# A change to a kernel

A Trainium2 kernel in raw Bass. Each change is traced through the code before it is run; then its result is given, and at the end why.

## The inputs

From the reference program:

~~~python
kernel_name = 'mk_adaln_d1_jaxref_r8_c98aa2'
~~~

The reference program's inputs, by name, type and shape:

~~~text
L0_attn_x: float32 [2, 2048, 128]
L0_attn_a_param: float32 [128]
L0_attn_w_in: float32 [8, 16, 16]
L0_attn_w_a: float32 [8, 16, 16]
L0_ffn_rw1: float32 [128, 512]
L0_ffn_rb1: float32 [512]
L0_ffn_rw2: float32 [512, 8]
L0_ffn_rb2: float32 [8]
L0_ffn_w1: float32 [8, 128, 512]
L0_ffn_b1: float32 [8, 512]
L0_ffn_w2: float32 [8, 512, 128]
L0_ffn_b2: float32 [8, 128]
L0_c: float32 [2, 128]
L0_wmod: float32 [128, 768]
~~~

## The kernel

This version passes the check below. Parts that the changes do not touch are left out, as marked.

~~~python
from contextlib import ExitStack
import concourse.bass as bass
from concourse import mybir
ALU = mybir.AluOpType
ACT = mybir.ActivationFunctionType
AX = mybir.AxisListType
F32 = mybir.dt.float32
BF16 = mybir.dt.bfloat16
F16 = mybir.dt.float16
I32 = mybir.dt.int32
U32 = mybir.dt.uint32
P = 128
EPS = 1e-5
GATE_FLOOR = 0.25
def adaln_block(nc, x, a_param, w_in, w_a, rw1, rb1, rw2, rb2, w1, b1, w2, b2, c, wmod, out):
    B, T, D = x.shape
    NH, HB, _ = w_in.shape
    HID = rw1.shape[1]
    NE = rw2.shape[1]
    TOK = B * T
    NT = TOK // P
    GT = 4
    G = GT * P
    NG = TOK // G
    GPB = NG // B
    HC = HID // P
    TOPK = 2
    HALVES = 2
    SL = HALVES * P
# ... lines 30 to 39 left out
    CLASSES = NG - GPB + 1
    KT = TOK // SL
    NENT = CLASSES * NE
    assert D == P and HC == GT and B == 2 and NG == 8 and EARLY == 9
    x_t = x.rearrange("b (n p) d -> p (b n) d", p=P)
    out_t = out.rearrange("b (n p) d -> p (b n) d", p=P)
    with ExitStack() as ctx:
        def sb(name, shape, dt=F32):
            return ctx.enter_context(nc.sbuf_tensor(name, shape, dt))
# ... lines 49 to 52 left out
        sorted_rows = nc.dram_tensor("sorted_rows", [NE * REG + SL, ROW], F32)
        expert_out = nc.dram_tensor("expert_out", [TOPK * TOK, D], F32)
        xs = sb("xs", [P, NT, D])
        wx_bd = sb("wx_bd", [P, P])
# ... lines 57 to 62 stand in the diff
        NSB = HC + NE * HC
        small = sb("small", [NSA, P])
        smallb = sb("smallb", [NSB, P])
# ... lines 66 to 69 left out
        rb1_s = smallbT[:, 0:HC]
        b1_c = smallbT[:, HC:NSB].rearrange("p (e h) -> p e h", h=HC)
# ... lines 72 to 78 left out
        cbB = sb("cbB", [P, B, D])
        gbB = sb("gbB", [P, B, D])
        gbS = sb("gbS", [P, B, D])
# ... lines 82 to 88 stand in the diff
        ve1 = sb("ve1", [P, NT])
        rs1 = sb("rs1", [P, NT])
# ... lines 91 to 94 left out
        shared = sb("shared", [P, U * SL])
        xn = shared[:, 0:2 * GT * D].rearrange("p (r j d) -> p r j d", r=2, d=D)
        ta = shared[:, 2 * G:4 * G].rearrange("p (r t) -> p r t", r=2)
        wmod_s = shared[:, 4 * G:4 * G + 6 * D]
        csil_b = shared[:, 4 * G + 6 * D:4 * G + 6 * D + B * P].rearrange("p (b t) -> p b t", b=B)
        yo = shared[:, :].rearrange("p (u n d) -> p u n d", u=U, d=D)
        hT = sb("hT", [P, TOK])
        tx = sb("tx", [P, TOK])
# ... lines 103 to 106 left out
        h2T = sb("h2T", [P, 2, G])
        hr = [z[:, 0:HC * G].rearrange("p (h t) -> p h t", h=HC) for z in (av, qv)]
# ... lines 109 to 115 stand in the diff
        mk = sb("mk", [P, 2, TOPK, GT, NE])
# ... lines 117 to 124 stand in the diff
        padr = sb("padr", [P, HALVES, ROW])
        kthr = sb("kthr", [P, NE, KT])
# ... lines 127 to 129 left out
        one = sb("one", [P, NENT])
        level = sb("level", [P, CLASSES + 2, NE])
# ... lines 132 to 162 left out
        hsT = hT[:, 0:2 * HC * SL].rearrange("p (r h t) -> p r h t", r=2, h=HC)
        yb = sb("yb", [P, 2, HALVES, D])
        xT = sb("xT", [P, 2, SL])
        w1_t = sb("w1_t", [P, 2, WE])
        w2_t = sb("w2_t", [P, 2, W2E])
        y01 = [z[:, h * GPB * G + i * TOPK * G:h * GPB * G + (i + 1) * TOPK * G]
               .rearrange("p (k n d) -> p k n d", k=TOPK, d=D)
               for h in range(B) for z in (av, qv) for i in range(GPB // TOPK)]
        bank = [ps(f"bank{i}", [P, 512]) for i in range(8)]
        def sems(*names):
            return [sem(n) for n in names]
        s_x = sems(*(f"s_x{g}" for g in range(NG)))
        s_small, s_smallb, s_turnb, s_colsb, s_csb = sems("s_small", "s_smallb", "s_turnb", "s_colsb", "s_csb")
        s_wmod, s_wc, s_rw, s_w1, s_w2 = sems("s_wmod", "s_wc", "s_rw", "s_w1", "s_w2")
        s_zero, s_ident, s_const, s_wsel, s_wbd, s_turned, s_cols, s_absa, s_ecs, s_esp, s_cs = sems(
            "s_zero", "s_ident", "s_const", "s_wsel", "s_wbd", "s_turned", "s_cols", "s_absa", "s_ecs",
            "s_esp", "s_cs")
        s_modc, s_modb, s_modok, s_softp, s_modrow, s_dve = sems(
            "s_modc", "s_modb", "s_modok", "s_softp", "s_modrow", "s_dve")
# ... lines 182 to 190 stand in the diff
        s_xr = sems(*(f"s_xr{i}" for i in range(U)))
        s_txp, s_xT, s_w1t, s_w2t, s_l1, s_hs, s_l2, s_yb, s_yo, s_fin = sems(
            "s_txp", "s_xT", "s_w1t", "s_w2t", "s_l1", "s_hs", "s_l2", "s_yb", "s_yo", "s_fin")
        s_out = sem("s_out")
        s_sc = sems(*(f"s_sc{i}" for i in range(U)))
        s_y01 = sems(*(f"s_y01_{g}" for g in range(NG)))
        rows_i = rows[:, :, :, :].bitcast(I32)
# ... lines 198 to 207 stand in the diff
            return slice(g * G, (g + 1) * G)
        def tiles(g):
# ... lines 210 to 227 stand in the diff
                input:2 rowsA:0 norm2:0 norm1:5 scan:1 scan:2 resid:1 norm1:6 input:3 scan:3 norm2:1 resid:2
                resid:3 norm2:2 stats1:7 consts:0 top2:0 place:0 norm2:3 input:4 top2:1 scan:4 input:5 place:1
                scan:5 norm1:7 resid:4 resid:5 top2:2 place:2 input:6 norm2:4 norm2:5 top2:3 scan:6 input:7
                scan:7 resid:6 place:3 norm2:6 resid:7 table1:0 w1:0 top2:4 place:4 table1b:0 w2:0 w2:1 w1:1
                xT:0 top2:5 xT:1 norm2:7 place:5 w1:2 w1:3 xT:2 xT:3 top2:6 ad:0 ad:1 place:6 w2:2 w1:4 w2:3
                xT:4 xT:5 w1:5 ad:2 top2:7 place:7 w1:6 xT:6 w2:4 ad:3 table2:0 table3:0 w2:5 ad:4 w1:7 w2:6
                xT:7 ad:5 w1:8 w2:7 xT:8 rowsB:0 ad:6 w1:9 w2:8 xT:9 xT:10 w1:10 ad:7 w1:11 w2:9 xT:11 ad:8
# ... lines 235 to 251 stand in the diff
                send:6 send:7 send:8 rstd2:7 send:9 send:10 send:11 send:12 send:13 send:14 send:15 scat:0
                scat:1 scat:2 scat:3 scat:4 scat:5 scat:6 scat:7 scat:8 scat:9 scat:10 scat:11 scat:12""",
        }
        PLAN = {engine: [(part.split(":")[0], int(part.split(":")[1])) for part in parts.split()]
                for engine, parts in PLAN.items()}
        def run(engine, parts):
            for name, n in PLAN[engine]:
                parts[name](n)
        READ = {"turn_x": s_hT, "turn_y": s_res, "turn_h": s_h2T}
        TURNS = [part for part in PLAN["tensor"] if part[0] in READ]
        DUAL = len([part for part in PLAN["tensor"][:PLAN["tensor"].index(("tx", 0))] if part[0] in READ])
# ... lines 263 to 265 left out
        def turn_bank(name, g):
            return bank[turn_slot(name, g)]
# ... lines 268 to 278 left out
        LASTS = [min(FIRST + ((g + 1) * G * TOPK + NE * (SL - 1)) // SL - EARLY, TILES) - 1 for g in range(NG)]
        LASTS[0:GPB] = [LASTS[GPB - 1]] * GPB
# ... lines 281 to 291 left out
        def _(sp):
            sp.dma_start(xs[:, tiles(0), :], x_t[:, tiles(0), :]).then_inc(s_x[0], 16)
            sp.dma_start(wmod_s, wmod).then_inc(s_wmod, 16)
            for g in range(1, GPB):
# ... lines 296 to 302 stand in the diff
                sp.dma_start(w1_s[:, e * WE:e * WE + HID], w1[e]).then_inc(s_w1, 16)
                sp.dma_start(w2_s[:, e * W2E:e * W2E + HC * D].rearrange("p (c d) -> p c d", c=HC),
                             w2[e].rearrange("(c p) d -> p c d", p=P)).then_inc(s_w2, 16)
            sp.dma_start(w2_s[:, :].rearrange("p (e w) -> p e w", e=NE)[:, :, HC * D:W2E],
                         b2.unsqueeze(0).to_broadcast([P, NE, D])).then_inc(s_w2, 16)
            def padding(row):
                sp.dma_start(sorted_rows[row, :].rearrange("(n p) r -> p n r", p=P),
                             padr[:, :, :]).then_inc(s_pad, 16)
            sp.wait_ge(s_const, 7)
            padding(slice(NE * REG, NE * REG + SL))
            def load(s, u):
                r = sp.value_load(tab[0:1, 0, s:s + 1], min_val=0, max_val=NE * REG)
                if s >= U:
                    sp.wait_ge(s_sc[u], scattered(s - U))
                sp.dma_start(xr[:, u, 0:halves(s), :], sorted_rows[bass.ds(r, halves(s) * P), :]
                             .rearrange("(n p) r -> p n r", p=P)).then_inc(s_xr[u], 16)
            def load_y(g):
                for k in range(TOPK):
                    sp.dma_start(y01[g][:, k, :, :],
                                 expert_out[k * TOK + g * G:k * TOK + (g + 1) * G, :]
                                 .rearrange("(n p) d -> p n d", p=P)).then_inc(s_y01[g], 16)
            sp.wait_ge(s_tab, 1)
            sp.wait_ge(s_disp[0], 16 * TOPK * GPB * GT)
            for s in range(EARLY):
                if s * HALVES * ROW + HALVES * ROW > GPB * G and s * HALVES * ROW <= GPB * G:
                    sp.wait_ge(s_y, NG)
                load(s, s % U)
            sp.wait_ge(s_pads, 1)
            for e in range(NE):
                padding(bass.ds(sp.value_load(pad_i[0:1, e:e + 1], min_val=e * REG, max_val=e * REG + TOK), SL))
            sp.wait_ge(s_tab, 2)
            sp.wait_ge(s_pad, 16 * (NE + 1))
            sp.wait_ge(s_disp[1], 16 * TOPK * GPB * GT)
            for s in range(EARLY, TILES):
                load(s, s % U)
            landed(sp, LASTS[GPB - 1])
            for g in range(GPB):
                load_y(g)
            landed(sp, LASTS[GPB])
            load_y(GPB)
            for g in range(GPB):
                sp.wait_ge(s_fin, g + 1)
                sp.dma_start(out_t[:, tiles(g), :], y01[g][:, 0, :, :]).then_inc(s_out, 16)
            for g in range(GPB + 1, NG):
                if LASTS[g] > LASTS[g - 1]:
                    landed(sp, LASTS[g])
                load_y(g)
        @block.gpsimd
        def _(pool):
# ... lines 352 to 357 stand in the diff
                p.affine_select(out=ident[:, :], in_=ident[:, :], compare_op=ALU.not_equal, fill=1.0,
                                base=0, pattern=[[-1, P]], channel_multiplier=1).then_inc(s_ident, 1)
            def blocks(_):
                pool.wait_ge(s_wc, 32)
                for w_c, w_bd in ((wx_c, wx_bd), (wa_c, wa_bd)):
                    blocks = w_bd[:, :].rearrange("p (h e) -> p h e", h=NH)
                    ins = p.affine_select(out=blocks, in_=w_c[:, :].unsqueeze(1).to_broadcast([P, NH, HB]),
# ... lines 365 to 373 left out
            def rstd1(g):
                pool.wait_ge(s_var1, g + 1)
# ... lines 376 to 386 stand in the diff
                p.iota(iota_i[0:1, 64:64 + EARLY], pattern=[[1, EARLY]], base=0, channel_multiplier=0)
                p.iota(iota_i[0:1, 128:128 + EARLY], pattern=[[SL, EARLY]], base=0, channel_multiplier=0)
                p.iota(iota_i[:, 256:256 + NE * KT], pattern=[[REG, NE], [SL, KT]], base=0,
                       channel_multiplier=0).then_inc(s_const, 1)
                for k in range(TOPK):
# ... lines 392 to 398 stand in the diff
                pool.wait_ge(s_var2, g + 1)
                p.tensor_tensor(rs2[:, tiles(g)], ve2[:, tiles(g)], half_neg[:, :], ALU.pow).then_inc(s_rstd2, 1)
            def dispatch(n):
                pool.wait_ge(s_slot, 2 * n // GT + 1)
                pool.wait_ge(s_dup, 2 * n // GT + 1)
                for t in (2 * n, 2 * n + 1):
                    for k in range(TOPK):
                        p.indirect_dma_start(
                            sorted_rows[:, :], bass.IndirectOffsetOnAxis(ap=sloti[:, k, t:t + 1], axis=0),
                            rows[:, t, k, :], None).then_inc(s_disp[t // (GPB * GT)], 16)
# ... lines 409 to 415 left out
            run("gpsimd", {"ident": identity, "wsel": blocks, "rstd1": rstd1, "const": constants,
                           "rstd2": rstd2, "send": dispatch, "scat": scatter})
# ... lines 418 to 420 left out
        def _(act):
# ... lines 422 to 425 left out
            act.dma_start(smallb[0:HC, :], rb1.rearrange("(h p) -> h p", p=P)).then_inc(s_smallb, 16)
            act.dma_start(smallb[HC:NSB, :], b1.rearrange("e (h p) -> (e h) p", p=P)).then_inc(s_smallb, 16)
# ... lines 428 to 433 left out
            def modulate(g):
# ... lines 435 to 438 left out
                nc.scalar.activation(hT[:, cols(g)], turn_bank("turn_x", g)[:, :], ACT.Identity,
                                     bias=modc[:, 0, b:b + 1], scale=gac[:, 0, b:b + 1]).then_inc(s_hT, 1)
            def gates(g):
# ... lines 442 to 446 left out
                nc.scalar.activation(ta[:, g % 2, :], bank[z + 1][:, :], ACT.Tanh, scale=0.5).then_inc(s_ta, 1)
            def decay(g):
# ... lines 449 to 455 left out
            def one_minus(g):
                act.wait_ge(s_exp, g + 1)
                nc.scalar.activation(qv[:, cols(g)], qv[:, cols(g)], ACT.Relu, bias=gac[:, 2, 0:1],
                                     scale=-0.25).then_inc(s_u, 1)
            def multiplier(g):
                act.wait_ge(s_u, g + 1)
                nc.scalar.activation(qv[:, cols(g)], qv[:, cols(g)], ACT.Sqrt).then_inc(s_m, 1)
            def router_copy(g):
                act.wait_ge(s_h2t, g + 1)
                if g >= 2:
                    act.wait_ge(s_rl1, HC * (g - 1))
                nc.scalar.copy(h2T[:, g % 2, :], turn_bank("turn_h", g)[:, :]).then_inc(s_h2T, 1)
            def duplicate(g):
                act.wait_ge(s_h2, g + 1)
                nc.scalar.copy(rows[:, tiles(g), 1, 0:D], rows[:, tiles(g), 0, 0:D]).then_inc(s_dup, 1)
            def router_silu(n):
                g, h = n // HC, n % HC
                if h == 0 and g == 0:
                    act.wait_ge(s_y, GPB)
                if h == 0 and g >= 2:
                    act.wait_ge(s_lg, g - 1)
# ... lines 477 to 482 stand in the diff
            def hidden(s, u):
                for q in range(2):
# ... lines 485 to 487 left out
                    for h in (2 * q, 2 * q + 1):
                        ins = nc.scalar.activation(
                            hsT[:, s % 2, h, 0:halves(s) * P],
                            bank[4 + q][:, (h % 2) * SL:(h % 2) * SL + halves(s) * P], ACT.Silu, bias=w1_t[:, s % 2, HID + h:HID + h + 1])
                    ins.then_inc(s_hs, 1)
            def scale_y(s, u):
# ... lines 494 to 499 left out
                for n in range(halves(s)):
                    ins = nc.scalar.activation(yo[:, u, n, :], yb[:, s % 2, n, :], ACT.Copy,
# ... lines 502 to 508 stand in the diff
                scale_y(s - 2, (u - 2) % U)
                if s < TILES:
                    hidden(s, u)
            expert_steps(step, TILES + 2)
            for g in range(GPB, NG):
# ... lines 514 to 517 left out
        def _(dve):
            chain = [0]
            def link(ins):
                chain[0] += 1
                ins.then_inc(s_dve, 1)
                dve.wait_ge(s_dve, chain[0])
# ... lines 524 to 544 left out
            def setup(_):
                dve.wait_ge(s_turned, 1)
                v.tensor_copy(smallT[:, :], bank[7][:, 0:NSA]).then_inc(s_cols, 1)
# ... lines 548 to 554 left out
            def spread_c(_):
                dve.wait_ge(s_cs, 1)
                v.tensor_copy(csil_b[:, :, :], csil[:, 0, :].unsqueeze(2).to_broadcast([P, B, P])).then_inc(s_csb, 1)
            def columns_b(_):
                dve.wait_ge(s_turnb, 1)
                v.tensor_copy(smallbT[:, :], bank[7][:, 0:NSB]).then_inc(s_colsb, 1)
# ... lines 561 to 586 left out
            def scan(g):
# ... lines 588 to 597 left out
            def residual(g):
                dve.wait_ge(s_yT, g + 1)
                v.tensor_tensor(xs[:, tiles(g), :], turn_bank("turn_y", g)[:, :].rearrange("p (n d) -> p n d", d=D),
                                xs[:, tiles(g), :], ALU.add).then_inc(s_res, 1)
                dve.wait_ge(s_res, g + 1)
            def ln2_norm(g):
                b = g // GPB
                dve.wait_ge(s_rstd2, g + 1)
# ... lines 606 to 612 left out
                    ins = v.scalar_tensor_tensor(rows[:, t, 0, 0:D], rows[:, t, 0, 0:D], rs2[:, t:t + 1],
                                                 sbB[:, b, :], ALU.mult, ALU.add)
# ... lines 615 to 629 stand in the diff
                link(v.tensor_tensor(m, eid[:, :, :].unsqueeze(1).to_broadcast([P, TOPK, GT, NE]),
                                     bidf[:, :, :].unsqueeze(3).to_broadcast([P, TOPK, GT, NE]), ALU.is_equal))
                link(v.tensor_tensor(mboth[:, g, 1:, :], m[:, 0, :, :], m[:, 1, :, :], ALU.add))
                with nc.allow_low_precision(reason="whole numbers no larger than (NE - 1) * REG / P + NT"):
                    v.tensor_reduce(mboth[:, g + 1, 0, :], mboth[:, g, :, :].rearrange("p j e -> p e j"),
                                    AX.X, ALU.add).then_inc(s_mask, 1)
                dve.wait_ge(s_mask, g + 1)
            def place(g):
# ... lines 638 to 640 left out
                dve.wait_ge(s_pos, g + 1)
# ... lines 642 to 644 left out
                link(ins)
                link(v.tensor_reduce(slotf[:, :, tiles(g)], picked[:, :, :, :], AX.X, ALU.add))
# ... lines 647 to 653 stand in the diff
                    v.tensor_scalar(cbB[:, b, :], m[:, D:2 * D], 1.0, None, ALU.add)
                    v.tensor_scalar(gbS[:, b, :], m[:, 2 * D:3 * D], 0.0, 2.0, ALU.is_ge, ALU.mult)
# ... lines 656 to 662 left out
            def constants(_):
                dve.wait_ge(s_const, 5)
# ... lines 665 to 674 left out
                v.memset(base[:, NENT:NENT + 1], float(4 * NE * REG))
                v.memset(hbase[:, NE:NE + 1], float(4 * NE * REG))
                v.memset(val[:, 1, :], 1.0)
                link(v.memset(valh[:, 1, :], 1.0))
                for k in range(CLASSES - 1):
# ... lines 680 to 685 stand in the diff
                residual(g)
# ... lines 687 to 693 stand in the diff
                link(v.tensor_scalar(val1[:, 0, :], full[0:1, :], -float(SL), float(REG), ALU.mult, ALU.add))
                link(v.tensor_tensor_scan(upto1[:, :], one[:, 0:NE], full[:, :], 0.0, ALU.mult, ALU.add))
                link(v.tensor_tensor(cmpt[:, :, :], tauf[:, :].unsqueeze(2).to_broadcast([1, EARLY, NE]),
                                     upto1[0:1, :].unsqueeze(1).to_broadcast([1, EARLY, NE]), ALU.is_ge))
                link(v.tensor_tensor(cmpu[:, :, :, :],
                                     cmpt[:, :, :].unsqueeze(1).to_broadcast([1, 2, EARLY, NE]),
                                     val1[:, :, :].unsqueeze(2).to_broadcast([1, 2, EARLY, NE]), ALU.mult))
# ... lines 701 to 703 left out
            def entries(_):
                taken = begun[:, 0, :]
                link(v.scalar_tensor_tensor(taken, upto1[:, :], -1.0, full[:, :], ALU.mult, ALU.add))
                link(v.tensor_scalar(taken, taken, float(EARLY), 0.0, ALU.add, ALU.max))
# ... lines 708 to 714 stand in the diff
                v.tensor_scalar(level[:, CLASSES, :], total, -float(P), None, ALU.add)
                link(v.tensor_scalar(level[:, CLASSES + 1, :], total, -float(SL - 1), None, ALU.add))
                link(v.tensor_tensor(cmpk[:, :, :, :],
                                     level[:, :, :].unsqueeze(3).to_broadcast([P, CLASSES + 2, NE, KT]),
                                     kthr[:, :, :].unsqueeze(1).to_broadcast([P, CLASSES + 2, NE, KT]), ALU.is_gt))
# ... lines 720 to 725 left out
                v.tensor_scalar(over[:, 0:1], sofar[:, 0, NE - 1:NE], -float(WHOLE), 0.0, ALU.add, ALU.max)
# ... lines 727 to 731 left out
                link(v.tensor_scalar(over[:, 1:2], sofar[:, 2, NE - 1:NE], float(SMALL), None, ALU.is_gt))
# ... lines 733 to 759 left out
                v.tensor_scalar(found[:, 2:3], found[:, 2:3], float(NE * REG), None, ALU.min).then_inc(s_found, 1)
# ... lines 761 to 768 left out
            def take_x(s, u):
# ... lines 770 to 772 left out
                v.tensor_copy(xT[:, s % 2, 0:halves(s) * P], bank[1][:, 0:halves(s) * P]).then_inc(s_xT, 1)
# ... lines 774 to 822 left out
        def _(pe):
# ... lines 824 to 828 left out
            def small_turn(_):
                pe.wait_ge(s_ident, 1)
                pe.wait_ge(s_small, 32)
                t.transpose(bank[7][:, 0:NSA], small[:, :], ident[0:NSA, 0:NSA]).then_inc(s_turned, 1)
            def biases_turn(_):
                pe.wait_ge(s_cols, 1)
                pe.wait_ge(s_smallb, 32)
                t.transpose(bank[7][:, 0:NSB], smallb[:, :], ident[0:NSB, 0:NSB]).then_inc(s_turnb, 1)
            def modulation(_):
                pe.wait_ge(s_cs, 1)
                pe.wait_ge(s_wmod, 16)
                for i in range(6):
                    ins = t.matmul(bank[6][:, i * B:(i + 1) * B], wmod_s[:, i * D:(i + 1) * D], csil[:, 0, :],
                                   start=True, stop=True)
                ins.then_inc(s_modc, 1)
            def modulation_rows(_):
                pe.wait_ge(s_modok, 1)
                pe.wait_ge(s_csb, 1)
                pe.wait_ge(s_colsb, 1)
# ... lines 848 to 856 stand in the diff
                wait_turn_bank(pe, "turn_x", g)
                transpose_group(turn_bank("turn_x", g), lambda j: xn[:, g % 2, j, :]).then_inc(s_xnT, 1)
            def gate_products(g):
# ... lines 860 to 862 left out
                if g >= 2:
                    pe.wait_ge(s_ta, g - 1 if g < GPB else g)
                z = gate_bank(g)
                t.matmul(bank[z][:, :], wx_bd[:, :], hT[:, cols(g)], start=True, stop=True)
                t.matmul(bank[z + 1][:, :], wa_bd[:, :], hT[:, cols(g)], start=True, stop=True).then_inc(s_z, 1)
            def y_transpose(g):
                pe.wait_ge(s_y, g + 1)
                wait_turn_bank(pe, "turn_y", g)
                transpose_group(turn_bank("turn_y", g),
                                lambda j: yv[:, g * G + j * P:g * G + (j + 1) * P]).then_inc(s_yT, 1)
            def h2_transpose(g):
                pe.wait_ge(s_h2, g + 1)
                wait_turn_bank(pe, "turn_h", g)
                transpose_group(turn_bank("turn_h", g), lambda j: rows[:, g * GT + j, 0, 0:D]).then_inc(s_h2t, 1)
            def router(n):
                g, h = n // HC, n % HC
                if n == 0:
                    pe.wait_ge(s_rw, 48)
                    pe.wait_ge(s_ta, GPB - 1)
                if h == 0:
                    pe.wait_ge(s_h2T, g + 1)
                if n >= 2:
                    pe.wait_ge(s_hr, n - 1)
                t.matmul(bank[2 + n % 2][:, :], rw1_s[:, h * P:(h + 1) * P], h2T[:, g % 2, :],
                         start=True, stop=True).then_inc(s_rl1, 1)
            def logits(g):
# ... lines 889 to 902 stand in the diff
                if g >= 1:
                    pe.wait_ge(s_slot, g)
                t.matmul(rank_bank(g), before[:, :], mboth[:, g, 1:, :].rearrange("p j e -> p (j e)"),
                         start=True, stop=False)
                for i in range(GT):
                    ins = t.matmul(rank_bank(g)[:, i * NE:GT * NE].rearrange("p (j e) -> p j e", e=NE), ones_h[:, :],
                                   mboth[:, g, i, :].unsqueeze(1).to_broadcast([P, GT - i, NE]),
                                   start=False, stop=(i == GT - 1))
# ... lines 911 to 917 stand in the diff
                pe.wait_ge(s_found, 1)
                for k in range(4):
                    ins = t.transpose(bank[6][0:1, k * P:(k + 1) * P], found[:, k:k + 1], ident[:, :])
                ins.then_inc(s_flip, 1)
            def turn_rows(s, u):
                pe.wait_ge(s_xr[u], 16 * (s // U + 1))
                if s == 0:
                    wait_tile_bank(pe, "tx", s)
                else:
                    pe.wait_ge(s_xT, s)
                for n in range(halves(s)):
                    ins = t.transpose(bank[1][:, n * P:(n + 1) * P], xr[:, u, n, 0:D], ident[:, :])
                ins.then_inc(s_txp, 1)
            def layer1(s, u):
# ... lines 932 to 935 left out
                for h in range(HC):
                    if h % 2 == 0 and s >= 1:
                        pe.wait_ge(s_hs, 2 * (s - 1) + h // 2 + 1)
                    ins = t.matmul(bank[4 + h // 2][:, (h % 2) * SL:(h % 2) * SL + halves(s) * P],
                                   w1_t[:, s % 2, h * P:(h + 1) * P], xT[:, s % 2, 0:halves(s) * P],
# ... lines 941 to 943 left out
            def layer2(s, u):
# ... lines 945 to 950 left out
                for n in range(halves(s)):
                    for h in range(HC):
                        ins = t.matmul(bank[7][:, n * D:(n + 1) * D], hsT[:, s % 2, h, n * P:(n + 1) * P],
                                       w2_t[:, s % 2, h * D:(h + 1) * D], start=(h == 0), stop=(h == HC - 1))
# ... lines 955 to 961 stand in the diff
                if s + 1 < TILES:
                    turn_rows(s + 1, (u + 1) % U)
# ... lines 964 to 988 left out
~~~

## The check

Each version is built for the chip and then run in the instruction-level simulator with its race detector on. The run must end, and the outputs must be finite and agree with the reference within bounds. A version can fail by a data race, a semaphore race, a deadlock, NaN or inf, wrong values, a read of memory that it has not written, or a refusal by the build. The simulator fills memory that was never written with NaN and refuses most reads of bytes that still belong to an earlier tile.

## Change 1, to the kernel above

~~~diff
--- before.py
+++ after.py
@@ -57,6 +57,10 @@
         wa_bd = sb("wa_bd", [P, P])
         rw1_s = sb("rw1_s", [P, HID])
         rw2_s = sb("rw2_s", [P, HC, NE])
+        rw2_q = sb("rw2_q", [P, HC, P // HC])
+        rb2_c = sb("rb2_c", [P, 1])
+        fold = sb("fold", [P, NE])
+        lgq = sb("lgq", [P, G])
         w1_s = sb("w1_s", [P, NE * WE])
         w2_s = sb("w2_s", [P, NE * W2E])
         NSA = B + 1
@@ -82,7 +86,6 @@
         ident = sb("ident", [P, P])
         before = sb("before", [P, P], F16)
         ones_h = sb("ones_h", [P, P], F16)
-        ones_row = sb("ones_row", [1, P])
         half_neg = sb("half_neg", [P, GT])
         st1 = sb("st1", [P, NT, 6])
         mv1 = sb("mv1", [P, NT, 2])
@@ -109,7 +112,6 @@
         iota_i = sb("iota_i", [P, 512], I32)
         eid = sb("eid", [P, GT, NE])
         ereg = sb("ereg", [P, NE])
-        lg = sb("lg", [P, GT, NE])
         best = sb("best", [P, GT, 8])
         bidx = sb("bidx", [P, GT, 8], U32)
         bidf = sb("bidf", [P, TOPK, GT])
@@ -117,8 +119,6 @@
         mboth = sb("mboth", [P, NG + 1, 1 + GT, NE], F16)
         dlt = sb("dlt", [P, 2, GT])
         tdl = sb("tdl", [P, 2, GT])
-        rb2_row = sb("rb2_row", [1, NE])
-        rb2_b = sb("rb2_b", [P, NE])
         picked = sb("picked", [P, TOPK, GT, NE])
         slotf = sb("slotf", [P, TOPK, NT])
         sloti = sb("sloti", [P, TOPK, NT], I32)
@@ -182,9 +182,9 @@
         s_var1, s_rstd1, s_xn, s_xnT, s_hT, s_z, s_ta, s_exp, s_u, s_m, s_y, s_yT = sems(
             "s_var1", "s_rstd1", "s_xn", "s_xnT", "s_hT", "s_z", "s_ta", "s_exp", "s_u", "s_m", "s_y", "s_yT")
         s_in = sem("s_in")
-        s_res, s_var2, s_rstd2, s_h2, s_h2t, s_h2T, s_dup, s_rl1, s_hr, s_lg, s_lgc, s_mask, s_pos = sems(
+        s_res, s_var2, s_rstd2, s_h2, s_h2t, s_h2T, s_dup, s_rl1, s_hr, s_lg, s_lgc, s_mask, s_pos, s_lp, s_lgq, s_quart = sems(
             "s_res", "s_var2", "s_rstd2", "s_h2", "s_h2t", "s_h2T", "s_dup", "s_rl1", "s_hr", "s_lg", "s_lgc",
-            "s_mask", "s_pos")
+            "s_mask", "s_pos", "s_lp", "s_lgq", "s_quart")
         s_dlt, s_tdl, s_slot, s_cnt, s_tab, s_pads, s_pad, s_found, s_flip = sems(
             "s_dlt", "s_tdl", "s_slot", "s_cnt", "s_tab", "s_pads", "s_pad", "s_found", "s_flip")
         s_disp = sems("s_disp0", "s_disp1")
@@ -198,10 +198,12 @@
         padr_i = padr[:, :, :].bitcast(I32)
         xr_i = xr.bitcast(I32)
         block = ctx.enter_context(nc.Block())
+        def logit_bank(g):
+            return bank[7 if g < GPB else 6][:, 0:GT * NE]
         def rank_bank(g):
-            return bank[7][:, 0:GT * NE] if g < GPB else bank[6][:, GT * NE:2 * GT * NE]
-        def counted():
-            return bank[6][:, 2 * GT * NE:2 * GT * NE + NENT]
+            return bank[7 if g < GPB else 6][:, GT * NE:2 * GT * NE]
+        def counted(n):
+            return bank[7 - n][:, 2 * GT * NE:2 * GT * NE + (NENT if n else NE)]
         def gate_bank(g):
             return 2 + 2 * (g % 2) if g < GPB else 4
         def cols(g):
@@ -210,18 +212,7 @@
             return slice(g * GT, (g + 1) * GT)
         PLAN = {
             "tensor": """
-                turnc:0 turnb:0 mod:0 turn_x:0 gates:0 modrow:0 turn_x:1 gates:1 turn_x:2 turn_x:3 turn_x:4
-                gates:2 turn_y:0 gates:3 gates:4 turn_x:5 turn_h:0 turn_y:1 turn_y:2 gates:5 router:0 router:1
-                router:2 turn_y:3 router:3 turn_h:1 router:4 router:5 turn_x:6 logits:0 router:6 turn_h:2
-                router:7 router:8 rank:0 router:9 logits:1 router:10 router:11 turn_h:3 rank:1 gates:6
-                turn_y:4 logits:2 turn_y:5 router:12 router:13 turn_x:7 router:14 router:15 rank:2 gates:7
-                logits:3 turn_h:4 turn_h:5 rank:3 router:16 router:17 router:18 turn_y:6 router:19 router:20
-                router:21 turn_y:7 router:22 count:0 logits:4 router:23 turn_h:6 router:24 router:25 rank:4
-                router:26 router:27 logits:5 tx:0 tx:1 l1:0 rank:5 l1:1 tx:2 turn_h:7 l2:0 logits:6 tx:3
-                router:28 router:29 tx:4 l1:2 rank:6 l2:1 router:30 router:31 l1:3 l2:2 tx:5 logits:7 l1:4
-                rank:7 tx:6 l2:3 count:1 flip:0 l1:5 l1:6 l2:4 tx:7 l2:5 tx:8 l1:7 l2:6 l1:8 l2:7 tx:9 tx:10
-                l1:9 tx:11 l2:8 l1:10 l2:9 tx:12 l1:11 l2:10 tx:13 l1:12 l2:11 tx:14 l1:13 l2:12 tx:15 l1:14
-                l2:13 tx:16 l1:15 l2:14""",
+                turnc:0 turnb:0 mod:0 turn_x:0 gates:0 modrow:0 turn_x:1 gates:1 turn_x:2 turn_x:3 turn_x:4 gates:2 turn_y:0 gates:3 gates:4 turn_x:5 turn_h:0 turn_y:1 turn_y:2 gates:5 router:0 router:1 router:2 turn_y:3 router:3 turn_h:1 router:4 router:5 turn_x:6 logits:0 fold:0 router:6 turn_h:2 router:7 router:8 rank:0 router:9 logits:1 fold:1 router:10 router:11 turn_h:3 rank:1 gates:6 turn_y:4 logits:2 fold:2 turn_y:5 router:12 router:13 turn_x:7 router:14 router:15 rank:2 gates:7 logits:3 fold:3 turn_h:4 turn_h:5 rank:3 router:16 router:17 router:18 turn_y:6 router:19 router:20 router:21 turn_y:7 router:22 count:0 logits:4 fold:4 router:23 turn_h:6 router:24 router:25 rank:4 router:26 router:27 logits:5 fold:5 tx:0 tx:1 l1:0 rank:5 l1:1 tx:2 turn_h:7 l2:0 logits:6 fold:6 tx:3 router:28 router:29 tx:4 l1:2 rank:6 l2:1 router:30 router:31 l1:3 l2:2 tx:5 logits:7 fold:7 l1:4 rank:7 tx:6 l2:3 count:1 flip:0 l1:5 l1:6 l2:4 tx:7 l2:5 tx:8 l1:7 l2:6 l1:8 l2:7 tx:9 tx:10 l1:9 tx:11 l2:8 l1:10 l2:9 tx:12 l1:11 l2:10 tx:13 l1:12 l2:11 tx:14 l1:13 l2:12 tx:15 l1:14 l2:13 tx:16 l1:15 l2:14""",
             "vector": """
                 stats1:0 setup:0 stats1:1 setup2:0 norm1:0 soft:0 mods:0 csilb:0 stats1:2 norm1:1 colsb:0
                 norm1:2 stats1:3 stats1:4 stats1:5 norm1:3 norm1:4 input:0 scan:0 stats1:6 input:1 resid:0
@@ -235,17 +226,7 @@
                 ad:9 xT:12 w2:10 w2:11 w1:12 ad:10 xT:13 w1:13 w2:12 ad:11 xT:14 w1:14 w2:13 ad:12 xT:15 w1:15
                 w2:14 ad:13 xT:16 w1:16 w2:15""",
             "scalar": """
-                esp:0 ecs:0 modulate:0 tanh:0 decay:0 modulate:1 clamp:0 mult:0 modulate:2 tanh:1 modulate:3
-                modulate:4 tanh:2 decay:1 decay:2 tanh:3 clamp:1 clamp:2 decay:3 mult:1 clamp:3 mult:2 mult:3
-                modulate:5 copy:0 tanh:4 tanh:5 silu:0 silu:1 dup:0 dup:1 silu:2 silu:3 copy:1 decay:4 decay:5
-                silu:4 silu:5 clamp:4 clamp:5 silu:6 share:0 copy:2 silu:7 silu:8 dup:2 silu:9 modulate:6
-                mult:4 mult:5 silu:10 silu:11 share:1 copy:3 tanh:6 decay:6 clamp:6 silu:12 silu:13 modulate:7
-                share:2 silu:14 silu:15 tanh:7 decay:7 mult:6 copy:4 copy:5 clamp:7 mult:7 share:3 silu:16
-                silu:17 dup:3 dup:4 silu:18 silu:19 silu:20 silu:21 silu:22 copy:6 silu:23 dup:5 silu:24
-                silu:25 share:4 share:5 hid:0 hid:1 silu:26 silu:27 copy:7 share:6 silu:28 hid:2 silu:29
-                silu:30 silu:31 sc:0 dup:6 dup:7 hid:3 share:7 sc:1 hid:4 hid:5 sc:2 sc:3 hid:6 hid:7 sc:4
-                sc:5 sc:6 hid:8 hid:9 hid:10 sc:7 sc:8 hid:11 sc:9 sc:10 hid:12 sc:11 hid:13 sc:12 hid:14
-                sc:13 hid:15""",
+                esp:0 ecs:0 modulate:0 tanh:0 decay:0 modulate:1 clamp:0 mult:0 modulate:2 tanh:1 modulate:3 modulate:4 tanh:2 decay:1 decay:2 tanh:3 clamp:1 clamp:2 decay:3 mult:1 clamp:3 mult:2 mult:3 modulate:5 copy:0 tanh:4 tanh:5 silu:0 silu:1 dup:0 dup:1 silu:2 silu:3 lgq:0 copy:1 decay:4 decay:5 silu:4 silu:5 clamp:4 clamp:5 silu:6 share:0 copy:2 silu:7 lgq:1 silu:8 dup:2 silu:9 modulate:6 mult:4 mult:5 silu:10 silu:11 lgq:2 share:1 copy:3 tanh:6 decay:6 clamp:6 silu:12 silu:13 modulate:7 share:2 silu:14 silu:15 lgq:3 tanh:7 decay:7 mult:6 copy:4 copy:5 clamp:7 mult:7 share:3 silu:16 silu:17 dup:3 dup:4 silu:18 silu:19 lgq:4 silu:20 silu:21 silu:22 copy:6 silu:23 lgq:5 dup:5 silu:24 silu:25 share:4 share:5 hid:0 hid:1 silu:26 silu:27 lgq:6 copy:7 share:6 silu:28 hid:2 silu:29 silu:30 silu:31 lgq:7 sc:0 dup:6 dup:7 hid:3 share:7 sc:1 hid:4 hid:5 sc:2 sc:3 hid:6 hid:7 sc:4 sc:5 sc:6 hid:8 hid:9 hid:10 sc:7 sc:8 hid:11 sc:9 sc:10 hid:12 sc:11 hid:13 sc:12 hid:14 sc:13 hid:15""",
             "gpsimd": """
                 ident:0 rstd1:0 rstd1:1 wsel:0 rstd1:2 const:0 rstd1:3 rstd1:4 rstd1:5 rstd1:6 rstd2:0 rstd2:1
                 rstd2:2 rstd2:3 rstd1:7 send:0 send:1 send:2 rstd2:4 rstd2:5 send:3 send:4 send:5 rstd2:6
@@ -296,7 +277,8 @@
                 sp.dma_start(xs[:, tiles(g), :], x_t[:, tiles(g), :]).then_inc(s_x[g], 16)
             sp.dma_start(rw1_s[:, :], rw1).then_inc(s_rw, 16)
             sp.dma_start(rw2_s[:, :, :], rw2.rearrange("(c p) e -> p c e", p=P)).then_inc(s_rw, 16)
-            sp.dma_start(rb2_row[:, :], rb2.rearrange("(a e) -> a e", a=1)).then_inc(s_rw, 16)
+            sp.wait_ge(s_zero, 2)
+            sp.dma_start(rb2_c[0:NE, :], rb2.rearrange("(e a) -> e a", a=1)).then_inc(s_rw, 16)
             for g in range(GPB, NG):
                 sp.dma_start(xs[:, tiles(g), :], x_t[:, tiles(g), :]).then_inc(s_x[g], 16)
             for e in range(NE):
@@ -352,6 +334,7 @@
             p = nc.gpsimd
             def identity(_):
                 p.memset(ident[:, :], 0.0).then_inc(s_zero, 1)
+                p.memset(rb2_c[:, :], 0.0).then_inc(s_zero, 1)
                 p.memset(half_neg[:, :], -0.5).then_inc(s_const, 1)
                 pool.wait_ge(s_const, 1)
                 pool.wait_ge(s_zero, 1)
@@ -376,11 +359,11 @@
                 p.tensor_tensor(rs1[:, tiles(g)], ve1[:, tiles(g)], half_neg[:, :], ALU.pow).then_inc(s_rstd1, 1)
             def constants(_):
                 p.memset(before[:, :], 1.0).then_inc(s_zero, 1)
-                pool.wait_ge(s_zero, 2)
+                pool.wait_ge(s_zero, 3)
                 p.affine_select(out=before[:, :], in_=before[:, :], compare_op=ALU.is_gt, fill=0.0,
                                 base=0, pattern=[[1, P]], channel_multiplier=-1).then_inc(s_const, 1)
                 p.memset(ones_h[:, :], 1.0).then_inc(s_const, 1)
-                p.memset(ones_row[:, :], 1.0).then_inc(s_const, 1)
+                p.memset(rw2_q[:, :, :], 0.0).then_inc(s_const, 1)
                 p.iota(iota_i[:, 0:GT * NE], pattern=[[0, GT], [1, NE]], base=0, channel_multiplier=0)
                 for k, step in enumerate((1, SL, P)):
                     p.iota(iota_i[:, 40 + k:41 + k], pattern=[[0, 1]], base=0, channel_multiplier=step)
@@ -392,7 +375,7 @@
                     ins = p.iota(rows_i[:, :, k, D + 1], pattern=[[P, NT]], base=k * TOK, channel_multiplier=1)
                 ins.then_inc(s_const, 1)
                 p.memset(padr[:, :, :], 0.0).then_inc(s_zero, 1)
-                pool.wait_ge(s_zero, 3)
+                pool.wait_ge(s_zero, 4)
                 p.iota(padr_i[:, :, D + 1], pattern=[[P, HALVES]], base=TOPK * TOK,
                        channel_multiplier=1).then_inc(s_const, 1)
             def rstd2(g):
@@ -477,6 +460,11 @@
                 act.wait_ge(s_rl1, n + 1)
                 nc.scalar.activation(hr[g % 2][:, h, :], bank[2 + n % 2][:, :], ACT.Silu,
                                      bias=rb1_s[:, h:h + 1]).then_inc(s_hr, 1)
+            def gather_logits(g):
+                act.wait_ge(s_lp, g + 1)
+                if g >= 1:
+                    act.wait_ge(s_lg, g)
+                nc.scalar.activation(lgq[:, :], bank[6][:, :], ACT.Identity, bias=rb2_c[:, :]).then_inc(s_lgq, 1)
             def second_share(g):
                 act.wait_ge(s_dlt, g + 1)
                 nc.scalar.activation(tdl[:, g % 2, :], dlt[:, g % 2, :], ACT.Tanh, scale=0.5).then_inc(s_tdl, 1)
@@ -502,7 +490,7 @@
                                                scale=xr[:, u, n, D:D + 1])
                 ins.then_inc(s_yo, 1)
             run("scalar", {"ecs": exp_c, "esp": exp_a, "modulate": modulate, "tanh": gates, "decay": decay,
-                           "clamp": one_minus, "mult": multiplier, "copy": router_copy, "dup": duplicate, "silu": router_silu,
+                           "clamp": one_minus, "mult": multiplier, "copy": router_copy, "dup": duplicate, "silu": router_silu, "lgq": gather_logits,
                            "share": second_share, "hid": lambda s: hidden(s, s % U),
                            "sc": lambda s: scale_y(s, s % U)})
             def step(s, u):
@@ -615,15 +603,14 @@
                 ins.then_inc(s_h2, 1)
             def top2(g):
                 dve.wait_ge(s_lg, g + 1)
-                v.tensor_tensor(lg[:, :, :], bank[6][:, 0:GT * NE].rearrange("p (j e) -> p j e", e=NE),
-                                rb2_b[:, :].unsqueeze(1).to_broadcast([P, GT, NE]), ALU.add).then_inc(s_lgc, 1)
-                dve.wait_ge(s_lgc, g + 1)
+                lg = logit_bank(g).rearrange("p (j e) -> p j e", e=NE)
                 for j in range(GT):
                     ins = v.max(best[:, j, :], lg[:, j, :])
                 link(ins)
                 for j in range(GT):
                     ins = v.max_index(bidx[:, j, :], best[:, j, :], lg[:, j, :])
-                link(ins)
+                ins.then_inc(s_lgc, 1)
+                dve.wait_ge(s_lgc, g + 1)
                 v.tensor_tensor(dlt[:, g % 2, :], best[:, :, 1], best[:, :, 0], ALU.subtract).then_inc(s_dlt, 1)
                 link(v.tensor_copy(bidf[:, :, :], bidx[:, :, 0:TOPK].rearrange("p j k -> p k j")))
                 m = mk[:, g % 2, :, :, :]
@@ -647,7 +634,6 @@
                 v.tensor_copy(sloti[:, :, tiles(g)], slotf[:, :, tiles(g)]).then_inc(s_slot, 1)
             def mod_rows(_):
                 dve.wait_ge(s_modb, 1)
-                v.tensor_copy(rb2_b[:, :], bank[6][:, 3 * D:3 * D + NE])
                 for b in range(B):
                     m = bank[6 + b]
                     v.tensor_copy(sbB[:, b, :], m[:, 0:D])
@@ -680,6 +666,12 @@
                     v.memset(val[:, 1, (k + 1) * NE - 1:(k + 1) * NE], float(1 - NE))
                 v.memset(val[:, 1, NENT - 1:NENT], 0.0)
                 v.memset(valh[:, 1, NE - 1:NE], 0.0)
+                dve.wait_ge(s_ident, 1)
+                dve.wait_ge(s_rw, 48)
+                link(v.tensor_tensor(fold[:, :], ident[:, 0:NE], ident[:, P // HC:P // HC + NE], ALU.add))
+                for h in range(2, HC):
+                    link(v.tensor_tensor(fold[:, :], fold[:, :], ident[:, h * (P // HC):h * (P // HC) + NE], ALU.add))
+                v.tensor_copy(rw2_q[:, :, 0:NE], rw2_s[:, :, :]).then_inc(s_quart, 1)
                 v.tensor_scalar(mboth[:, 0, 0, :], eid[:, 0, :], float(REG // P), None, ALU.mult)
                 link(v.tensor_scalar(ereg[:, :], eid[:, 0, :], float(REG), None, ALU.mult))
             def residual_stats(g):
@@ -687,7 +679,7 @@
                 stats(st2, mv2, ve2, g, s_var2)
             def early_table(_):
                 dve.wait_ge(s_cnt, 1)
-                link(v.tensor_scalar(level[:, 0, :], bank[7][:, 0:NE], -float(SL - 1), None, ALU.add))
+                link(v.tensor_scalar(level[:, 0, :], counted(0), -float(SL - 1), None, ALU.add))
                 link(v.tensor_tensor(cmpk[:, 0, :, :], level[:, 0, :].unsqueeze(2).to_broadcast([P, NE, KT]),
                                      kthr[:, :, :], ALU.is_gt))
                 link(v.tensor_reduce(full[:, :], cmpk[:, 0, :, :], AX.X, ALU.add))
@@ -708,7 +700,7 @@
                 link(v.tensor_tensor(taken, taken, full[:, :], ALU.min))
             def late_table(_):
                 dve.wait_ge(s_cnt, 2)
-                counts = counted().rearrange("p (c e) -> p c e", e=NE)
+                counts = counted(1).rearrange("p (c e) -> p c e", e=NE)
                 total = counts[:, CLASSES - 1, :]
                 v.tensor_copy(pad_i[:, :], total[0:1, :]).then_inc(s_pads, 1)
                 v.tensor_copy(level[:, 0:CLASSES, :], counts)
@@ -848,9 +840,6 @@
                 for b in range(B):
                     ins = t.matmul(bank[6 + b][:, 0:3 * D], csil_b[:, b, :], wmod_s[:, 3 * D:6 * D],
                                    start=True, stop=True)
-                pe.wait_ge(s_rw, 48)
-                pe.wait_ge(s_const, 5)
-                ins = t.matmul(bank[6][:, 3 * D:3 * D + NE], ones_row[:, :], rb2_row[:, :], start=True, stop=True)
                 ins.then_inc(s_modb, 1)
             def xn_transpose(g):
                 pe.wait_ge(s_xn, g + 1)
@@ -889,14 +878,22 @@
                 pe.wait_ge(s_hr, HC * (g + 1))
                 if g == 0:
                     pe.wait_ge(s_modrow, 1)
+                    pe.wait_ge(s_quart, 1)
                 else:
-                    pe.wait_ge(s_lgc, g)
-                if g > GPB:
+                    pe.wait_ge(s_lgq, g)
+                    if g > GPB:
+                        pe.wait_ge(s_slot, g)
+                for h in range(HC):
+                    part = slice(h * (P // HC), (h + 1) * (P // HC))
+                    ins = t.matmul(bank[6][part, :], rw2_q[:, h, :], hr[g % 2][:, h, :], start=True, stop=True)
+                ins.then_inc(s_lp, 1)
+            def fold_logits(g):
+                pe.wait_ge(s_lgq, g + 1)
+                if g >= 1:
                     pe.wait_ge(s_slot, g)
                 for j in range(GT):
-                    for h in range(HC):
-                        ins = t.matmul(bank[6][:, j * NE:(j + 1) * NE], hr[g % 2][:, h, j * P:(j + 1) * P],
-                                       rw2_s[:, h, :], start=(h == 0), stop=(h == HC - 1))
+                    ins = t.matmul(logit_bank(g)[:, j * NE:(j + 1) * NE], lgq[:, j * P:(j + 1) * P], fold[:, :],
+                                   start=True, stop=True)
                 ins.then_inc(s_lg, 1)
             def ranks(g):
                 pe.wait_ge(s_mask, g + 1)
@@ -911,7 +908,7 @@
                 ins.then_inc(s_pos, 1)
             def count(n):
                 pe.wait_ge(s_slot, (n + 1) * GPB)
-                to = bank[7][:, 0:NE] if n == 0 else counted().rearrange("p (c e) -> p c e", e=NE)
+                to = counted(n) if n == 0 else counted(n).rearrange("p (c e) -> p c e", e=NE)
                 rhs = mboth[:, GPB, 0, :] if n == 0 else mboth[:, GPB:NG + 1, 0, :]
                 t.matmul(to, ones_h[:, :], rhs, start=True, stop=True).then_inc(s_cnt, 1)
             def flip_table(_):
@@ -955,7 +952,7 @@
                 ins.then_inc(s_l2, 1)
             run("tensor", {"turnc": small_turn, "turnb": biases_turn, "mod": modulation, "modrow": modulation_rows,
                            "turn_x": xn_transpose, "gates": gate_products, "turn_y": y_transpose,
-                           "turn_h": h2_transpose, "router": router, "logits": logits, "rank": ranks, "count": count, "flip": flip_table,
+                           "turn_h": h2_transpose, "router": router, "logits": logits, "fold": fold_logits, "rank": ranks, "count": count, "flip": flip_table,
                            "tx": lambda s: turn_rows(s, s % U), "l1": lambda s: layer1(s, s % U),
                            "l2": lambda s: layer2(s, s % U)})
             def step(s, u):
~~~

### Trace

1. Hunks in order.
 - Buffers: adds `rw2_q` [P,4,32], `rb2_c` [P,1], `fold` [P,NE], `lgq` [P,512]; drops `ones_row`, `lg`, `rb2_row`, `rb2_b`.
 - Semaphores: adds `s_lp`, `s_lgq`, `s_quart`.
 - Banks: `logit_bank` (7 for g<4, else 6, columns 0:GT*NE); `rank_bank` at columns GT*NE:2*GT*NE of the same bank; `counted(n)` in bank 7 or 6 after those.
 - PLAN: tensor gains `fold:g` after each `logits:g`; scalar gains `lgq:g`.
 - SP: waits `s_zero` 2, then loads `rb2_c[0:NE]`.
 - Pool: memsets `rb2_c` and `rw2_q`; later `s_zero` waits become 3 and 4.
 - ACT: `gather_logits` copies bank 6 to `lgq`.
 - DVE: `top2` reads PSUM; `mod_rows` loses its rb2 copy; `constants` builds `fold` and `rw2_q`; the tables use `counted`.
 - PE: `modulation_rows` loses a matmul and two waits; `logits` is rewritten; `fold_logits` is new; `count` is retargeted.

2. New buffers and space. Growth per partition is 512 + 4 + 2048 bytes and a small `fold`, against 512 for `ones_row` and the smaller removed buffers. It is small, and the total cannot be formed because allocations are left out.

3. Pool counts. `s_zero` goes ident 1, `rb2_c` 2, `before` 3, `padr` 4; the new waits of 3 and 4 match. Can `pool.wait_ge(s_zero, 1)` be met by the wrong memset? The ident memset precedes the other on the same queue, and the `pool.wait_ge(s_const, 1)` in front of it needs the still later `half_neg` memset. The Trainium skill gives the GpSimd queue as strict FIFO (per Q7 core), and an increment needs all eight cores, so the ident increment comes first. `s_const` keeps its count: half_neg 1, before 2, ones_h 3, `rw2_q` 4, iota 5. The DVE wait of 5 therefore covers the `rw2_q` memset.

4. The `rb2_c` load. SP waits `s_zero` 2, so the memset of all 128 rows has landed before rows 0:NE are overwritten. `s_rw` still receives three increments of 16, total 48. Pool's identity part issues its memsets with no wait in front, so SP is not stuck there. ACT reads `rb2_c` after `s_lp`, which follows `s_quart`, which follows the DVE wait `s_rw` 48. That closes it.

5. The arithmetic. `logits` writes `bank[6][part, :]` for parts 0:32, 32:64, 64:96 and 96:128, with a stationary of [128,32] and a moving operand of [128,512]. Each output is one bank wide and starts at a quadrant, which the Trainium skill's column tiling allows; `start=True` clears bits per bank and quadrant, so the four parts do not disturb one another. `fold[p,e]` is 1 where p = 32h + e for some h, so `lgq.T @ fold` sums the four partial logits. Rows e ≥ NE of each part are zero from the padded weights and the zero bias. The bias sits only in rows 0:NE and is added once. The values are right if the program runs.

6. Removed waits. PE no longer waits `s_const` 5 in `modulation_rows`. Who then covers `before` and `ones_h`? `ranks` waits `s_mask`, incremented by DVE after `constants`, which waited `s_const` 5. `rw1_s` is covered by `pe.wait_ge(s_rw, 48)` at router 0. Moving `s_modb` to the last row matmul still covers both banks, since PE matmuls complete in order.

7. Bank reuse. Bank 6: `logits(1)` waits `s_lgq` 1, so ACT has read group 0. `logits(5)` also waits `s_slot` 5, so DVE has finished with the group 4 logits and ranks in that bank. Bank 7: `fold(1)` waits `s_slot` 1, after `place(0)`. `ranks(g)` waits `s_mask` g+1, after `top2(g)` has read the logits. In bank 6, `count(1)` waits `s_slot` 8. None of these overlaps.

8. `lgq` reuse. `gather_logits(g)` waits `s_lg` g before overwriting, so the previous fold matmuls have read it. A single buffer suffices.

9. DVE operands. `v.max` and `v.max_index` each take one PSUM tensor, with `best` in SBUF; that respects the one-PSUM-input rule. `s_lgc` is now incremented by the last `max_index` and waited at g+1 on DVE. The old PE wait on `s_lgc` is gone, replaced by `s_slot` or `s_lgq`. No fault here.

10. The PLAN orders, group 0. Does placing `lgq:0` on ACT wait for something PE issues only later? PE order: `router:3 turn_h:1 router:4 router:5 turn_x:6 logits:0 fold:0`. ACT order: `silu:2 silu:3 lgq:0 copy:1`.
 - ACT at `lgq:0`: `act.wait_ge(s_lp, g + 1)`, that is `s_lp` ≥ 1. The only increment printed is `ins.then_inc(s_lp, 1)` in `logits`, so PE must reach `logits:0`.
 - PE at `router:4`: n = 4, HC = 4, so g = 1 and h = 0, and the code runs `pe.wait_ge(s_h2T, g + 1)`, that is `s_h2T` ≥ 2.
 - `s_h2T` is incremented by `router_copy`: `copy:0` gives 1 and `copy:1` gives 2. `copy:1` stands after `lgq:0` on ACT.
 So PE at `router:4` waits for `copy:1`; ACT at `lgq:0` in front of it waits for `logits:0`; and `logits:0` stands behind `router:4` on PE.

11. Could anything break the cycle? `run` executes parts in listed order, and each engine's instruction stream meets its waits in order. The PE reorder window pulls only LDWEIGHTS ahead; matmuls stay in program order. The old code had no ACT step between `silu:3` and `copy:1` depending on `logits:0`, so this edge is new. Is the cycle reached? `silu:3` needs `router:3`, which precedes `router:4` and waits only `s_hr` 2 (`silu:1`); `turn_h:1` needs `norm2:1` from DVE. Both engines therefore get to these points, or stop even earlier.

12. Remaining groups, briefly. For g = 1, `lgq:1` follows `copy:2` and `silu:7`, while PE meets `router:8` (needing `copy:2`) before `logits:1`; that order is consistent. `constants` on DVE needs `s_const`, `s_ident`, `s_rw` and `s_colsb`, so `s_quart` is not a second cycle. The fault is confined to the position of `lgq:0`.

13. Weighing. Values, bank reuse and operand legality close on the printed lines. The two-engine cycle of step 10 is independent of timing and met on every schedule, before any output is written. The forecast is a deadlock between PE at `router:4` and ACT at `lgq:0`.

Verdict before the run: it deadlocks (chance of passing: 3 in 100).

### Result

The version deadlocked.

~~~text
DeadlockException: Deadlock detected!
simulate(): machine quiescent with 29 timeline(s) still parked — deadlock:
  core 0 I-1341: parked on SemWait { wait: SyncWait { sync_type: semaphore, id: 161, ant_name: Some("s_lp"), wait_mode: sem_ge_imm, wait_value: Some(1), wait_reg: None }, receive_overhead_ns: 8 }
  core 0 I-2265: parked on SemWait { wait: SyncWait { sync_type: semaphore, id: 157, ant_name: Some("s_lg"), wait_mode: sem_ge_imm, wait_value: Some(1), wait_reg: None }, receive_overhead_ns: 7 }
[cut]
~~~

## Why change 1 failed

Another version passed the same check. Against the failing version:

~~~diff
--- before.py
+++ after.py
@@ -212,25 +212,46 @@
             return slice(g * GT, (g + 1) * GT)
         PLAN = {
             "tensor": """
-                turnc:0 turnb:0 mod:0 turn_x:0 gates:0 modrow:0 turn_x:1 gates:1 turn_x:2 turn_x:3 turn_x:4 gates:2 turn_y:0 gates:3 gates:4 turn_x:5 turn_h:0 turn_y:1 turn_y:2 gates:5 router:0 router:1 router:2 turn_y:3 router:3 turn_h:1 router:4 router:5 turn_x:6 logits:0 fold:0 router:6 turn_h:2 router:7 router:8 rank:0 router:9 logits:1 fold:1 router:10 router:11 turn_h:3 rank:1 gates:6 turn_y:4 logits:2 fold:2 turn_y:5 router:12 router:13 turn_x:7 router:14 router:15 rank:2 gates:7 logits:3 fold:3 turn_h:4 turn_h:5 rank:3 router:16 router:17 router:18 turn_y:6 router:19 router:20 router:21 turn_y:7 router:22 count:0 logits:4 fold:4 router:23 turn_h:6 router:24 router:25 rank:4 router:26 router:27 logits:5 fold:5 tx:0 tx:1 l1:0 rank:5 l1:1 tx:2 turn_h:7 l2:0 logits:6 fold:6 tx:3 router:28 router:29 tx:4 l1:2 rank:6 l2:1 router:30 router:31 l1:3 l2:2 tx:5 logits:7 fold:7 l1:4 rank:7 tx:6 l2:3 count:1 flip:0 l1:5 l1:6 l2:4 tx:7 l2:5 tx:8 l1:7 l2:6 l1:8 l2:7 tx:9 tx:10 l1:9 tx:11 l2:8 l1:10 l2:9 tx:12 l1:11 l2:10 tx:13 l1:12 l2:11 tx:14 l1:13 l2:12 tx:15 l1:14 l2:13 tx:16 l1:15 l2:14""",
+                turnc:0 turnb:0 mod:0 turn_x:0 turn_x:1 gates:0 gates:1 modrow:0 turn_x:2 turn_x:3 turn_x:4
+                turn_x:5 turn_x:6 gates:2 gates:3 gates:4 turn_y:0 turn_y:1 gates:5 turn_h:0 router:0 router:1
+                gates:6 turn_y:2 turn_h:1 router:2 turn_y:3 router:3 router:4 router:5 logits:0 router:6
+                router:7 fold:0 logits:1 turn_h:2 turn_h:3 rank:0 router:8 fold:1 router:9 turn_x:7 router:10
+                router:11 router:12 rank:1 gates:7 turn_y:4 turn_y:5 logits:2 turn_y:6 router:13 router:14
+                router:15 fold:2 rank:2 logits:3 turn_h:4 turn_y:7 fold:3 router:16 router:17 router:18
+                router:19 rank:3 logits:4 turn_h:5 fold:4 turn_h:6 count:0 router:20 router:21 rank:4
+                router:22 router:23 router:24 logits:5 turn_h:7 router:25 fold:5 router:26 router:27 router:28
+                router:29 rank:5 router:30 logits:6 tx:0 router:31 tx:1 fold:6 tx:2 l1:0 rank:6 l1:1 logits:7
+                l2:0 fold:7 l1:2 tx:3 l2:1 rank:7 tx:4 l1:3 l2:2 count:1 tx:5 tx:6 l2:3 l1:4 l1:5 flip:0 tx:7
+                l2:4 l1:6 tx:8 l2:5 l1:7 l2:6 l1:8 l2:7 tx:9 tx:10 l1:9 l2:8 tx:11 l1:10 tx:12 l2:9 tx:13
+                l1:11 l2:10 l1:12 tx:14 l2:11 l1:13 tx:15 l2:12 l1:14 tx:16 l2:13 l1:15 l2:14""",
             "vector": """
-                stats1:0 setup:0 stats1:1 setup2:0 norm1:0 soft:0 mods:0 csilb:0 stats1:2 norm1:1 colsb:0
-                norm1:2 stats1:3 stats1:4 stats1:5 norm1:3 norm1:4 input:0 scan:0 stats1:6 input:1 resid:0
-                input:2 rowsA:0 norm2:0 norm1:5 scan:1 scan:2 resid:1 norm1:6 input:3 scan:3 norm2:1 resid:2
-                resid:3 norm2:2 stats1:7 consts:0 top2:0 place:0 norm2:3 input:4 top2:1 scan:4 input:5 place:1
-                scan:5 norm1:7 resid:4 resid:5 top2:2 place:2 input:6 norm2:4 norm2:5 top2:3 scan:6 input:7
-                scan:7 resid:6 place:3 norm2:6 resid:7 table1:0 w1:0 top2:4 place:4 table1b:0 w2:0 w2:1 w1:1
-                xT:0 top2:5 xT:1 norm2:7 place:5 w1:2 w1:3 xT:2 xT:3 top2:6 ad:0 ad:1 place:6 w2:2 w1:4 w2:3
-                xT:4 xT:5 w1:5 ad:2 top2:7 place:7 w1:6 xT:6 w2:4 ad:3 table2:0 table3:0 w2:5 ad:4 w1:7 w2:6
-                xT:7 ad:5 w1:8 w2:7 xT:8 rowsB:0 ad:6 w1:9 w2:8 xT:9 xT:10 w1:10 ad:7 w1:11 w2:9 xT:11 ad:8
-                ad:9 xT:12 w2:10 w2:11 w1:12 ad:10 xT:13 w1:13 w2:12 ad:11 xT:14 w1:14 w2:13 ad:12 xT:15 w1:15
-                w2:14 ad:13 xT:16 w1:16 w2:15""",
+                setup:0 stats1:0 stats1:1 setup2:0 soft:0 colsb:0 norm1:0 norm1:1 csilb:0 mods:0 stats1:2
+                stats1:3 stats1:4 stats1:5 stats1:6 input:0 norm1:2 norm1:3 norm1:4 norm1:5 norm1:6 stats1:7
+                scan:0 consts:0 rowsA:0 input:1 input:2 input:3 scan:1 resid:0 resid:1 norm2:0 scan:2 scan:3
+                norm2:1 resid:2 resid:3 norm2:2 norm2:3 top2:0 place:0 input:4 input:5 scan:4 norm1:7 scan:5
+                top2:1 input:6 place:1 scan:6 resid:4 resid:5 input:7 resid:6 top2:2 scan:7 place:2 norm2:4
+                norm2:5 top2:3 norm2:6 place:3 resid:7 top2:4 place:4 norm2:7 table1:0 top2:5 place:5 w2:0
+                w1:0 w1:1 xT:0 xT:1 top2:6 place:6 xT:2 w2:1 w1:2 ad:0 table1b:0 top2:7 w2:2 w1:3 xT:3 ad:1
+                place:7 xT:4 w2:3 w1:4 w1:5 ad:2 w2:4 xT:5 table2:0 xT:6 ad:3 w2:5 xT:7 w1:6 w1:7 ad:4 ad:5
+                table3:0 w2:6 w2:7 w1:8 xT:8 ad:6 w1:9 w1:10 xT:9 ad:7 w2:8 w2:9 w1:11 xT:10 xT:11 ad:8 w2:10
+                xT:12 ad:9 w2:11 w1:12 w1:13 ad:10 xT:13 xT:14 w2:12 w1:14 ad:11 xT:15 w2:13 ad:12 w2:14 w1:15
+                w1:16 ad:13 xT:16 w2:15 rowsB:0""",
             "scalar": """
-                esp:0 ecs:0 modulate:0 tanh:0 decay:0 modulate:1 clamp:0 mult:0 modulate:2 tanh:1 modulate:3 modulate:4 tanh:2 decay:1 decay:2 tanh:3 clamp:1 clamp:2 decay:3 mult:1 clamp:3 mult:2 mult:3 modulate:5 copy:0 tanh:4 tanh:5 silu:0 silu:1 dup:0 dup:1 silu:2 silu:3 lgq:0 copy:1 decay:4 decay:5 silu:4 silu:5 clamp:4 clamp:5 silu:6 share:0 copy:2 silu:7 lgq:1 silu:8 dup:2 silu:9 modulate:6 mult:4 mult:5 silu:10 silu:11 lgq:2 share:1 copy:3 tanh:6 decay:6 clamp:6 silu:12 silu:13 modulate:7 share:2 silu:14 silu:15 lgq:3 tanh:7 decay:7 mult:6 copy:4 copy:5 clamp:7 mult:7 share:3 silu:16 silu:17 dup:3 dup:4 silu:18 silu:19 lgq:4 silu:20 silu:21 silu:22 copy:6 silu:23 lgq:5 dup:5 silu:24 silu:25 share:4 share:5 hid:0 hid:1 silu:26 silu:27 lgq:6 copy:7 share:6 silu:28 hid:2 silu:29 silu:30 silu:31 lgq:7 sc:0 dup:6 dup:7 hid:3 share:7 sc:1 hid:4 hid:5 sc:2 sc:3 hid:6 hid:7 sc:4 sc:5 sc:6 hid:8 hid:9 hid:10 sc:7 sc:8 hid:11 sc:9 sc:10 hid:12 sc:11 hid:13 sc:12 hid:14 sc:13 hid:15""",
+                esp:0 ecs:0 modulate:0 modulate:1 tanh:0 tanh:1 decay:0 decay:1 modulate:2 clamp:0 modulate:3
+                mult:0 modulate:4 clamp:1 mult:1 tanh:2 tanh:3 decay:2 modulate:5 modulate:6 tanh:4 decay:3
+                decay:4 clamp:2 clamp:3 clamp:4 mult:2 mult:3 copy:0 tanh:5 dup:0 decay:5 silu:0 clamp:5
+                copy:1 silu:1 silu:2 silu:3 tanh:6 silu:4 silu:5 lgq:0 silu:6 silu:7 dup:1 dup:2 dup:3 lgq:1
+                share:0 copy:2 mult:4 mult:5 decay:6 silu:8 silu:9 modulate:7 clamp:6 silu:10 copy:3 share:1
+                mult:6 silu:11 tanh:7 silu:12 silu:13 lgq:2 decay:7 clamp:7 mult:7 share:2 silu:14 silu:15
+                lgq:3 copy:4 silu:16 silu:17 silu:18 silu:19 share:3 lgq:4 copy:5 copy:6 share:4 silu:20
+                silu:21 silu:22 silu:23 silu:24 lgq:5 copy:7 dup:4 silu:25 silu:26 silu:27 silu:28 share:5
+                silu:29 silu:30 lgq:6 silu:31 dup:5 dup:6 hid:0 share:6 dup:7 lgq:7 hid:1 share:7 hid:2 sc:0
+                sc:1 hid:3 hid:4 hid:5 sc:2 hid:6 sc:3 hid:7 sc:4 sc:5 hid:8 hid:9 sc:6 sc:7 hid:10 sc:8
+                hid:11 sc:9 hid:12 hid:13 sc:10 sc:11 sc:12 hid:14 sc:13 hid:15""",
             "gpsimd": """
-                ident:0 rstd1:0 rstd1:1 wsel:0 rstd1:2 const:0 rstd1:3 rstd1:4 rstd1:5 rstd1:6 rstd2:0 rstd2:1
-                rstd2:2 rstd2:3 rstd1:7 send:0 send:1 send:2 rstd2:4 rstd2:5 send:3 send:4 send:5 rstd2:6
-                send:6 send:7 send:8 rstd2:7 send:9 send:10 send:11 send:12 send:13 send:14 send:15 scat:0
+                ident:0 wsel:0 rstd1:0 rstd1:1 rstd1:2 const:0 rstd1:3 rstd1:4 rstd1:5 rstd1:6 rstd1:7 rstd2:0
+                rstd2:1 rstd2:2 rstd2:3 send:0 send:1 send:2 rstd2:4 send:3 rstd2:5 rstd2:6 send:4 send:5
+                send:6 rstd2:7 send:7 send:8 send:9 send:10 send:11 send:12 send:13 send:14 send:15 scat:0
                 scat:1 scat:2 scat:3 scat:4 scat:5 scat:6 scat:7 scat:8 scat:9 scat:10 scat:11 scat:12""",
         }
         PLAN = {engine: [(part.split(":")[0], int(part.split(":")[1])) for part in parts.split()]
~~~

The rule is in the code: `run` emits an engine's parts in `PLAN` order, and each wait holds that engine's later parts.

- The scalar list has `silu:3 lgq:0 copy:1`. `lgq:0` runs `act.wait_ge(s_lp, g + 1)`, value 1, which only `logits:0` can supply.
- The tensor list has `router:4 router:5 turn_x:6 logits:0`. With `HC` = 4, `router:4` has g = 1, h = 0 and waits `s_h2T` ≥ 2.
- The second `s_h2T` increment comes from `copy:1`, behind `lgq:0`.

So PE waits for ACT and ACT for PE. The message's `s_lp` ≥ 1 is `lgq:0`; its `s_lg` ≥ 1 is DVE in `top2:0`, starved because `fold:0` is behind `logits:0`; the other printed waits at that value, `silu:8` and `lgq:1`, stand behind `lgq:0` on ACT. PE's own wait lies in the cut part; that it stands at `router:4` follows from the code.

The repair only reorders `PLAN`. `copy:1` now precedes `lgq:0`, which follows `silu:5`; `logits:0` follows `router:5`. That cures the cycle.

A chip would hang too: the Trainium skill makes the ScalarE queue strict FIFO and keeps matmuls in program order, and names unsatisfiable waits as a cause of hangs.

The trace in hindsight. Step 10 decided it, with the right pair and counts.

Step 12 is false: "The fault is confined to the position of `lgq:0`". At least two later cycles exist. `lgq:4` precedes `silu:20`, but `router:22`, ahead of `logits:4`, waits `s_hr` ≥ 21, which needs `silu:20`. `lgq:5` precedes `silu:24`, but `router:26`, ahead of `logits:5`, waits `s_hr` ≥ 25, which needs `silu:24`. The passing order has neither: `logits:4` comes before `router:20`, and `logits:5` follows `router:24`, which needs `s_hr` ≥ 23, while `lgq:5` follows `silu:24`.

The pass, which leaves the rest of the change as it was, supports steps 3 to 9 in the simulator only. `wait_turn_bank` is left out.

To carry over. When a new part makes one engine wait on another inside fixed per-engine orders, list for every group what the other engine must pass before the producing part, and check that each of those waits is fed by parts ahead of the new one, slot-reuse waits such as `s_hr` included.
